# A change to a kernel

A Trainium2 kernel in Tile for eight cores. Each change is traced through the code before it is run; then its result is given, and at the end why.

## The inputs

From the reference program:

~~~python
kernel_name = 'mk_macaron_d1_jaxref_r8_b293f8'
~~~

The reference program's inputs, by name, type and shape, before any split over the cores:

~~~text
L0_attn_x: bfloat16 [2, 2048, 128]
L0_attn_rope_cos: bfloat16 [508, 4]
L0_attn_rope_sin: bfloat16 [508, 4]
L0_attn_wq: bfloat16 [128, 128]
L0_attn_wk: bfloat16 [128, 128]
L0_attn_wv: bfloat16 [128, 128]
L0_attn_wo: bfloat16 [128, 128]
L0_attn_q_norm_w: bfloat16 [8]
L0_attn_k_norm_w: bfloat16 [8]
L0_ffn_gate_w: bfloat16 [8, 128]
L0_ffn_w_gate: bfloat16 [8, 128, 176]
L0_ffn_w_up: bfloat16 [8, 128, 176]
L0_ffn_w_down: bfloat16 [8, 176, 128]
L0_ffn_sw_gate: bfloat16 [128, 176]
L0_ffn_sw_up: bfloat16 [128, 176]
L0_ffn_sw_down: bfloat16 [176, 128]
L0_ffn_shared_gate_w: bfloat16 [1, 128]
~~~

## The kernel

This version passes the check below.

~~~python
import math
import numpy as np
import ml_dtypes
import concourse.tile as tile
import concourse.bass as bass
from concourse import mybir
A = mybir.ActivationFunctionType
O = mybir.AluOpType
AX = mybir.AxisListType
BF = mybir.dt.bfloat16
F16 = mybir.dt.float16
F32 = mybir.dt.float32
I32 = mybir.dt.int32
GROUPS = [list(range(8))]
NCH = 13
SHIFT = 50.0
BG = 1.8
def input_shard_spec():
    return {}
def _selector():
    s = np.zeros((9, NCH * 128), np.float32)
    for i in range(1584):
        s[i // 176, i] = 1.0
    return s.astype(ml_dtypes.bfloat16)
def _rope_pad():
    t = np.zeros((64, 8), np.float32)
    t[:, 0:4] = 1.0
    return t.astype(ml_dtypes.bfloat16)
class Kern:
    def __init__(self, tc, ins, outs, cp, wp, pp):
        self.tc, self.nc, self.ins, self.out = tc, tc.nc, ins, outs[0]
        self.cp, self.wp, self.pp = cp, wp, pp
    def ps(self, tag, shape, dt, name):
        return self.pp.tile(shape, dt, name=name, tag=tag, bufs=3 if tag == "S" else 1)
    def consts(self):
        nc, cp, ins = self.nc, self.cp, self.ins
        self.x0 = []
        warm = cp.tile([128, 512], BF, name="pe_warm")
        nc.vector.memset(warm[:], 0.0)
        pw = self.ps("S", [128, 2, 512], F32, "pe_warm_out")
        for _ in range(20):
            nc.tensor.matmul(pw[:, 0, :], warm[:, 0:128], warm[:], start=True, stop=True)
        pid = nc.sync.partition_id()
        for h in range(2):
            xb = cp.tile([128, 2, 128], BF, name=f"xb{h}")
            x = ins["L0_attn_x"]
            nc.sync.dma_start(out=xb[0:64, 0, :], in_=x[h, bass.ds(pid * 64, 64), :])
            nc.sync.dma_start(out=xb[64:128, 0, :], in_=x[h, bass.ds(pid * 64 + 1536, 64), :])
            nc.sync.dma_start(out=xb[:, 1, :], in_=x[h, bass.ds(pid * 128 + 512, 128), :])
            self.x0.append(xb)
        ones = self.ones = cp.tile([128, 128], F32, name="ones")
        nc.gpsimd.memset(ones[:], 1.0)
        self.mhalf = cp.tile([128, 64], F32, name="mhalf")
        nc.gpsimd.memset(self.mhalf[:], -0.5)
        warm = cp.tile([128, 1], F32, name="warm")
        nc.scalar.activation(warm[:], ones[:, 0:1], A.Silu)
        self.id32 = cp.tile([128, 128], F32, name="id32")
        nc.gpsimd.affine_select(out=self.id32[:], in_=ones[:], compare_op=O.is_equal, fill=0.0, base=0,
                                pattern=[[-1, 128]], channel_multiplier=1)
        self.id16 = cp.tile([128, 128], F16, name="id16")
        nc.vector.tensor_copy(self.id16[:], self.id32[:])
        self.idb = cp.tile([128, 128], BF, name="idb")
        nc.vector.tensor_copy(self.idb[:], self.id32[:])
        gw = self.gw = cp.tile([9, 128], BF, name="gw")
        nc.scalar.dma_start(out=gw[0:8, :], in_=ins["L0_ffn_gate_w"][:, :])
        nc.scalar.dma_start(out=gw[8:9, :], in_=ins["L0_ffn_shared_gate_w"][:, :])
        self.wg = cp.tile([128, NCH * 128], BF, name="wg")
        self.wu = cp.tile([128, NCH * 128], BF, name="wu")
        for w, a, b in ((self.wg, "L0_ffn_w_gate", "L0_ffn_sw_gate"), (self.wu, "L0_ffn_w_up", "L0_ffn_sw_up")):
            eng = nc.scalar if w is self.wg else nc.sync
            eng.dma_start(out=w[:, 0:1408].rearrange("p (e i) -> p e i", e=8), in_=ins[a].rearrange("e h i -> h e i"))
            eng.dma_start(out=w[:, 1408:1584], in_=ins[b][:, :])
        self.sel = cp.tile([128, NCH * 128], BF, name="sel")
        nc.gpsimd.memset(self.sel[:], 0.0)
        selt = self.nc.inline_tensor(_selector(), name="selt")
        nc.gpsimd.dma_start(out=self.sel[0:9, :], in_=selt[:, :])
        self.wd = cp.tile([128, NCH, 128], BF, name="wd")
        nc.sync.dma_start(out=self.wd[:, 0:11, :], in_=ins["L0_ffn_w_down"].rearrange("e i h -> (e i) h").rearrange("(c p) h -> p c h", p=128))
        nc.scalar.dma_start(out=self.wd[:, 11, :], in_=ins["L0_ffn_sw_down"][0:128, :])
        nc.scalar.dma_start(out=self.wd[0:48, 12, :], in_=ins["L0_ffn_sw_down"][128:176, :])
        wraw = self.wraw = cp.tile([128, 4, 128], BF, name="wraw")
        for i, n in enumerate(("wq", "wk", "wv", "wo")):
            (nc.sync if i % 2 else nc.scalar).dma_start(out=wraw[:, i, :], in_=ins["L0_attn_" + n][:, :])
        nw = cp.tile([128, 2, 8], BF, name="nw")
        for i, n in enumerate(("q_norm_w", "k_norm_w")):
            nc.gpsimd.dma_start(out=nw[:, i, :], in_=ins["L0_attn_" + n][:].unsqueeze(0).broadcast_to([128, 8]))
        dram = self.nc.dram_tensor("rope_tab", [512, 8], BF)
        padt = self.nc.inline_tensor(_rope_pad(), name="rope_pad")
        nc.gpsimd.dma_start(out=dram[0:4, :], in_=padt[0:4, :])
        nc.gpsimd.dma_start(out=dram[4:512, 0:4], in_=ins["L0_attn_rope_cos"][:, :])
        nc.gpsimd.dma_start(out=dram[4:512, 4:8], in_=ins["L0_attn_rope_sin"][:, :])
        pidg = nc.gpsimd.partition_id()
        rb = cp.tile([128, 8], BF, name="rb")
        nc.gpsimd.dma_start(out=rb[0:64, :], in_=padt[:, :])
        nc.gpsimd.dma_start(out=rb[64:128, :], in_=dram[bass.ds(pidg * 64, 64), :])
        self.cos = cp.tile([128, 8], F32, name="cos")
        self.sin = cp.tile([128, 8], F32, name="sin")
        c4 = self.cos[:].rearrange("p (d two) -> p d two", two=2)
        s4 = self.sin[:].rearrange("p (d two) -> p d two", two=2)
        for i in range(2):
            nc.gpsimd.tensor_copy(c4[:, :, i], rb[:, 0:4])
        nc.gpsimd.tensor_scalar(s4[:, :, 0], rb[:, 4:8], -1.0, None, op0=O.mult)
        nc.gpsimd.tensor_copy(s4[:, :, 1], rb[:, 4:8])
        self.wqk = cp.tile([128, 2, 16, 8], F32, name="wqk")
        nc.vector.tensor_scalar(self.wqk[:, 0], nw[:, 0:1, :].broadcast_to([128, 16, 8]), 1.0 / math.sqrt(8.0), None, op0=O.mult)
        nc.vector.tensor_copy(self.wqk[:, 1], nw[:, 1:2, :].broadcast_to([128, 16, 8]))
        self.qtok, self.ktok, self.vown, self.kall, self.vall, self.kown = [], [], [], [], [], []
        for h in range(2):
            q = cp.tile([128, 2, 4, 4, 32], F16, name=f"qtok{h}")
            k = cp.tile([128, 2, 2, 4, 32], F16, name=f"ktok{h}")
            v = cp.tile([128, 2, 16, 9], F16, name=f"vown{h}")
            nc.gpsimd.memset(q[:], 0.0)
            nc.gpsimd.memset(k[:], 0.0)
            nc.gpsimd.memset(k[:, :, :, :, 16], 1.0)
            nc.gpsimd.memset(v[:, :, :, 8], 1.0)
            self.qtok.append(q)
            self.ktok.append(k)
            self.vown.append(v)
            self.kown.append(cp.tile([128, 2, 256], F16, name=f"kown{h}"))
            self.kall.append(cp.tile([128, 8, 2, 256], F16, name=f"kall{h}"))
            self.vall.append(cp.tile([128, 8, 2 * 16 * 9], F16, name=f"vall{h}"))
        self.cTs = [cp.tile([128, 256], F16, name=f"cT{i}") for i in range(2)]
        self.qz = [cp.tile([128, 4, 256], F16, name=f"qz{i}") for i in range(2)]
        for z in self.cTs + self.qz:
            nc.gpsimd.memset(z[:], 0.0)
        self.nc_ = 0
        self.hold = self.tail = False
    def prep_gate(self):
        nc, cp, gw = self.nc, self.cp, self.gw
        pt = self.ps("m", [128, 9], BF, "pt_gw")
        nc.tensor.transpose(pt[:], gw[:], self.idb[0:9, 0:9])
        self.gwT = cp.tile([128, 9], BF, name="gwT")
        nc.vector.tensor_copy(self.gwT[:, 0:8], pt[:, 0:8])
        nc.vector.tensor_scalar(self.gwT[:, 8:9], pt[:, 8:9], 0.5, None, op0=O.mult)
    def prep_weights(self):
        nc, cp, wraw = self.nc, self.cp, self.wraw
        pw = self.ps("m", [128, 4, 128], BF, "pt_w")
        for i in range(4):
            nc.tensor.transpose(pw[:, i, :], wraw[:, i, :], self.idb[:])
        self.wqkvo = cp.tile([128, 512], BF, name="wqkvo")
        nc.vector.tensor_copy(self.wqkvo[:], pw[:].rearrange("p a b -> p (a b)"))
    def rsqrt(self, x, scale, eps, n, pre):
        nc, wp = self.nc, self.wp
        v = wp.tile([128, n], F32, name=pre + "_rv", tag=f"rs_v{n}", bufs=2)
        nc.vector.tensor_scalar(v[:], x, scale, eps, op0=O.mult, op1=O.add)
        y = wp.tile([128, n], F32, name=pre + "_rs", tag=f"rs_y{n}", bufs=2)
        if n <= 2:
            nc.gpsimd.tensor_tensor(y[:], v[:], self.mhalf[:, 0:n], op=O.pow)
            return y
        sh = wp.tile([128, n], I32, name=pre + "_sh", tag=f"rs_sh{n}", bufs=2)
        nc.vector.tensor_scalar(sh[:], v[:].bitcast(I32), 1, None, op0=O.logical_shift_right)
        nc.vector.tensor_scalar(y[:].bitcast(I32), sh[:], -1.0, float(0x5F3759DF), op0=O.mult, op1=O.add)
        t = wp.tile([128, n], F32, name=pre + "_t", tag=f"rs_t{n}", bufs=2)
        for _ in range(2):
            nc.vector.tensor_tensor(t[:], y[:], y[:], op=O.mult)
            nc.vector.scalar_tensor_tensor(t[:], v[:], -0.5, t[:], op0=O.mult, op1=O.mult)
            nc.vector.scalar_tensor_tensor(y[:], t[:], 1.5, y[:], op0=O.add, op1=O.mult)
        return y
    def layernorm(self, x, pre, split):
        nc, wp = self.nc, self.wp
        st = wp.tile([128, 2, 6], F32, name=pre + "_st", tag="ln_st", bufs=2)
        mv = wp.tile([128, 2, 2], F32, name=pre + "_mv", tag="ln_mv", bufs=2)
        for j in range(2):
            nc.vector.bn_stats(st[:, j, :], x[:, j, :])
        for j in range(2):
            nc.vector.bn_aggr(mv[:, j, :], st[:, j, :])
        rs = self.rsqrt(mv[:, :, 1], 1.0, 1e-5, 2, pre)
        hi = wp.tile([128, 2, 128], F16, name=pre + "_hi", tag="ln_hi", bufs=2)
        if not split:
            for j in range(2):
                nc.vector.tensor_scalar(hi[:, j, :], x[:, j, :], mv[:, j, 0:1], rs[:, j:j + 1], op0=O.subtract, op1=O.mult)
            return hi, None
        xn = wp.tile([128, 2, 128], F32, name=pre + "_xn", tag="ln_xn", bufs=2)
        for j in range(2):
            nc.vector.tensor_scalar(xn[:, j, :], x[:, j, :], mv[:, j, 0:1], rs[:, j:j + 1], op0=O.subtract, op1=O.mult)
        nc.vector.tensor_copy(hi[:], xn[:])
        lo = wp.tile([128, 2, 128], F16, name=pre + "_lo", tag="ln_lo", bufs=2)
        nc.vector.tensor_tensor(lo[:], xn[:], hi[:], op=O.subtract)
        return hi, lo
    def ln_steps(self, x, pre, split, res):
        nc, wp = self.nc, self.wp
        g = nc.gpsimd
        st = wp.tile([128, 2, 6], F32, name=pre + "_st", tag="ln_st", bufs=2)
        mv = wp.tile([128, 2, 2], F32, name=pre + "_mv", tag="ln_mv", bufs=2)
        for j in range(2):
            nc.vector.bn_stats(st[:, j, :], x[:, j, :])
        yield 0.5
        for j in range(2):
            nc.vector.bn_aggr(mv[:, j, :], st[:, j, :])
        rs = self.rsqrt(mv[:, :, 1], 1.0, 1e-5, 2, pre)
        yield 1.0
        hi = wp.tile([128, 2, 128], F16, name=pre + "_hi", tag="ln_hi", bufs=2)
        if not split:
            for j in range(2):
                nc.vector.tensor_scalar(hi[:, j, :], x[:, j, :], mv[:, j, 0:1], rs[:, j:j + 1], op0=O.subtract, op1=O.mult)
            res.append((hi, None))
            yield 0.5
            return
        xn = wp.tile([128, 2, 128], F32, name=pre + "_xn", tag="ln_xn", bufs=2)
        for j in range(2):
            nc.vector.tensor_scalar(xn[:, j, :], x[:, j, :], mv[:, j, 0:1], rs[:, j:j + 1], op0=O.subtract, op1=O.mult)
        yield 0.5
        nc.vector.tensor_copy(hi[:], xn[:])
        lo = wp.tile([128, 2, 128], F16, name=pre + "_lo", tag="ln_lo", bufs=2)
        g.tensor_tensor(lo[:], xn[:], hi[:], op=O.subtract)
        res.append((hi, lo))
        yield 1.0
    def gating(self, lg, pre, bg):
        nc, wp = self.nc, self.wp
        e = nc.gpsimd if bg else nc.vector
        t8 = wp.tile([128, 2, 8], F32, name=pre + "_t8", tag="f_t8", bufs=2)
        for j in range(2):
            nc.vector.max(t8[:, j, :], lg[:, j, 0:8])
        yield 0.4
        nb = wp.tile([128, 2], F32, name=pre + "_nb", tag="f_nb", bufs=2)
        e.tensor_tensor(nb[:], t8[:, :, 0], t8[:, :, 1], op=O.add)
        e.tensor_scalar(nb[:], nb[:], -0.5, None, op0=O.mult)
        e.memset(t8[:, :, 2:8], 3.0e38)
        yield 0.7 * bg
        rp = wp.tile([128, 2, 8], F32, name=pre + "_rp", tag="f_rp", bufs=2)
        for j in range(2):
            nc.vector.match_replace(rp[:, j, :], t8[:, j, :], lg[:, j, 0:8], -3.0e38)
        mk = wp.tile([128, 2, 9], F32, name=pre + "_mk", tag="f_mk", bufs=2)
        nc.gpsimd.memset(mk[:], 1.0)
        nc.vector.tensor_tensor(mk[:, :, 0:8], rp[:], lg[:, :, 0:8], op=O.not_equal)
        th = wp.tile([128, 2, 9], F32, name=pre + "_th", tag="f_th", bufs=2)
        for j in range(2):
            nc.scalar.activation(th[:, j, 0:8], lg[:, j, 0:8], A.Tanh, bias=nb[:, j:j + 1], scale=1.0)
        nc.scalar.activation(th[:, :, 8], lg[:, :, 8], A.Tanh)
        yield 2.0 * bg
        yield 2.0 * bg
        c = wp.tile([128, 2, 9], F16, name=pre + "_c", tag="f_c", bufs=2)
        nc.vector.scalar_tensor_tensor(c[:], th[:], 1.0, mk[:], op0=O.add, op1=O.mult)
        yield 0.5
        pc = self.ps("m", [9, 256], F16, pre + "_pc")
        for j in range(2):
            nc.tensor.transpose(pc[:, j * 128:(j + 1) * 128], c[:, j, :], self.id16[:])
        self.cT = self.cTs[self.nc_ % 2]
        self.nc_ += 1
        nc.vector.tensor_copy(self.cT[0:9, :], pc[:])
        yield 0.5
    def spread(self, cT, pre):
        nc = self.nc
        d = nc.dram_tensor(pre + "_cd", [9, 256], F16)
        nc.sync.dma_start(out=d[:, :], in_=cT[0:9, :])
        cb = self.cp.tile([128, NCH, 256], F16, name=pre + "_cb")
        for e in range(9):
            a, end = 176 * e, 176 * e + 176
            while a < end:
                n = min(end, (a // 128 + 1) * 128) - a
                nc.sync.dma_start(out=cb[a % 128:a % 128 + n, a // 128, :], in_=d[e:e + 1, :].broadcast_to([n, 256]))
                a += n
        return cb
    def ffn(self, x, y, pre, bg):
        nc, wp = self.nc, self.wp
        if bg:
            res = []
            yield from self.ln_steps(x, pre, True, res)
            hi, lo = res[0]
        else:
            hi, lo = self.layernorm(x, pre, True)
        pt = self.ps("m", [128, 4, 128], F16, pre + "_pt")
        for j in range(2):
            nc.tensor.transpose(pt[:, j, :], hi[:, j, :], self.id16[:])
        xT = wp.tile([128, 4, 128], F16, name=pre + "_xT", tag="f_xT", bufs=2)
        if not bg:
            nc.vector.tensor_copy(xT[:, 0:2], pt[:, 0:2])
        for j in range(2):
            nc.tensor.transpose(pt[:, 2 + j, :], lo[:, j, :], self.id16[:])
        nc.vector.tensor_copy(xT[:, (0 if bg else 2):4], pt[:, (0 if bg else 2):4])
        xhT = xT[:, 0:2, :].rearrange("p a b -> p (a b)")
        yield 0.4
        pl = self.ps("m", [128, 2, 16], F32, pre + "_pl")
        for j in range(2):
            nc.tensor.matmul(pl[:, j, 0:9], xT[:, j, :], self.gwT[:], start=True, stop=False)
            nc.tensor.matmul(pl[:, j, 0:9], xT[:, 2 + j, :], self.gwT[:], start=False, stop=True)
        lg = wp.tile([128, 2, 9], F32, name=pre + "_lg", tag="f_lg", bufs=2)
        nc.vector.tensor_copy(lg[:], pl[:, :, 0:9])
        yield 0.3
        yield from self.gating(lg, pre, bg)
        cT = self.cT
        hh = wp.tile([128, NCH, 256], F16, name=pre + "_h", tag="f_h", bufs=2)
        if bg:
            cb = self.spread(cT, pre)
            for c0 in range(0, NCH, 2):
                n = min(2, NCH - c0)
                rows = 128 if n == 2 else 48
                def mm(w, rhs, name):
                    if self.tail:
                        p = self.ps("S", [128, 2, 512], F32, f"{pre}_{name}{c0}")[:, 0, :]
                        for i in range(n):
                            cc = c0 + i
                            nc.tensor.matmul(p[0:rows, i * 256:(i + 1) * 256], w[:, cc * 128:cc * 128 + rows], rhs, start=True, stop=True)
                        return p[0:rows, 0:n * 256]
                    p = self.ps("m", [128, 512], F32, f"{pre}_{name}{c0}")
                    for i in (*range(n), 0):
                        cc = c0 + i
                        nc.tensor.matmul(p[0:rows, i * 256:(i + 1) * 256], w[:, cc * 128:cc * 128 + rows], rhs, start=True, stop=True)
                    return p[0:rows, 0:n * 256]
                def tl(name):
                    return wp.tile([128, 512], F16, name=f"{pre}_{name}{c0}", tag="f_" + name, bufs=2)[0:rows, 0:n * 256]
                hv = hh[0:rows, c0:c0 + n, :].rearrange("p a b -> p (a b)")
                sg = tl("sgb")
                G = mm(self.wg, xhT, "g")
                if self.tail:
                    nc.scalar.activation(sg, G, A.Silu)
                    yield 0
                    U = mm(self.wu, xhT, "u")
                    nc.vector.tensor_tensor(hv, U, sg, op=O.mult)
                    yield 0
                    continue
                th = tl("th")
                nc.scalar.activation(th, G, A.Tanh, scale=0.5)
                nc.vector.scalar_tensor_tensor(sg, th, 1.0, G, op0=O.add, op1=O.mult)
                yield 1.6
                U = mm(self.wu, xhT, "u")
                nc.vector.scalar_tensor_tensor(hv, U, 0.5, sg, op0=O.mult, op1=O.mult)
                yield 1.5
            for c0 in range(0, NCH, 4):
                m = min(4, NCH - c0)
                rows = 128 if m == 4 else 48
                hv = hh[0:rows, c0:c0 + m, :]
                nc.vector.tensor_tensor(hv, hv, cb[0:rows, c0:c0 + m, :], op=O.mult)
                yield 0.3
        else:
            for c0 in range(0, NCH, 4):
                m = min(4, NCH - c0)
                cs = wp.tile([128, 4, 256], F16, name=f"{pre}_cs{c0}", tag="f_cs", bufs=2)
                for p0 in range(c0, c0 + m, 2):
                    n = min(2, NCH - p0)
                    rows = 128 if n == 2 else 48
                    gu = self.ps("S", [128, 2, 512], F32, f"{pre}_gu{p0}")
                    for a, w in ((0, self.wg), (1, self.wu)):
                        for i in range(n):
                            cc = p0 + i
                            nc.tensor.matmul(gu[0:rows, a, i * 256:(i + 1) * 256], w[:, cc * 128:cc * 128 + rows], xhT, start=True, stop=True)
                    sg = wp.tile([128, 512], F16, name=f"{pre}_sg{p0}", tag="f_sg", bufs=4)
                    nc.scalar.activation(sg[0:rows, 0:n * 256], gu[0:rows, 0, 0:n * 256], A.Silu)
                    hv = hh[0:rows, p0:p0 + n, :].rearrange("p a b -> p (a b)")
                    nc.vector.tensor_tensor(hv, gu[0:rows, 1, 0:n * 256], sg[0:rows, 0:n * 256], op=O.mult)
                    yield 0
                rows = 128 if m == 4 else 48
                CB = self.ps("S", [128, 2, 512], F32, f"{pre}_cb{c0}")
                cv = CB[:].rearrange("p a b -> p (a b)")
                for i in range(m):
                    cc = c0 + i
                    nc.tensor.matmul(cv[0:rows, i * 256:(i + 1) * 256], self.sel[:, cc * 128:cc * 128 + rows], cT[:], start=True, stop=True)
                nc.scalar.copy(cs[0:rows, 0:m].rearrange("p a b -> p (a b)"), cv[0:rows, 0:m * 256])
                hv = hh[0:rows, c0:c0 + m, :].rearrange("p a b -> p (a b)")
                nc.vector.tensor_tensor(hv, hv, cs[0:rows, 0:m].rearrange("p a b -> p (a b)"), op=O.mult)
                yield 0
        po = self.ps("m", [128, 2, 128], F32, pre + "_po")
        self.hold = True
        for j in range(2):
            for cc in range(NCH):
                rows = 128 if cc < 12 else 48
                nc.tensor.matmul(po[:, j, :], hh[0:rows, cc, j * 128:(j + 1) * 128], self.wd[0:rows, cc, :], start=(cc == 0), stop=(cc == NCH - 1))
                if cc in (4, 9) or (cc == NCH - 1 and not j):
                    yield 0.5 * bg
        nc.vector.scalar_tensor_tensor(y, po[:], 0.25, x[:], op0=O.mult, op1=O.add)
        self.hold = False
        yield 0.4
    def qkv(self, x, h, bg):
        nc, wp = self.nc, self.wp
        pre = f"a{h}"
        e = nc.gpsimd if bg else nc.vector
        if bg:
            res = []
            yield from self.ln_steps(x, pre, False, res)
            hi = res[0][0]
        else:
            hi, _ = self.layernorm(x, pre, False)
        pt = self.ps("m", [128, 2, 128], F16, pre + "_pt")
        for j in range(2):
            nc.tensor.transpose(pt[:, j, :], hi[:, j, :], self.id16[:])
        xT = wp.tile([128, 2, 128], F16, name=pre + "_xT", tag="a_xT", bufs=2)
        nc.vector.tensor_copy(xT[:], pt[:])
        yield 0.4
        sq = wp.tile([128, 2, 256], F32, name=pre + "_sq", tag="a_sq", bufs=1)
        if bg:
            raw = wp.tile([128, 2, 256], F32, name=pre + "_raw", tag="a_raw", bufs=1)
            for j in range(2):
                pj = self.ps("m", [128, 256], F32, f"{pre}_qk{j}")
                nc.tensor.matmul(pj[:], xT[:, j, :], self.wqkvo[:, 0:256], start=True, stop=True)
                nc.vector.tensor_copy(raw[:, j], pj[:])
                yield 0.4
            nc.gpsimd.tensor_tensor(sq[:], raw[:], raw[:], op=O.mult)
            pv = self.ps("m", [128, 2, 128], F32, f"{pre}_v")
            for j in range(2):
                nc.tensor.matmul(pv[:, j], xT[:, j, :], self.wqkvo[:, 256:384], start=True, stop=True)
            nc.vector.tensor_copy(self.vown[h][:, :, :, 0:8], pv[:].rearrange("p j (h d) -> p j h d", d=8))
            yield 1.5
            yield 1.5
            src = raw
        else:
            ps = [self.ps("m", [128, 512], F32, pre + "_qkv0"), self.ps("pv", [128, 512], F32, pre + "_qkv1")]
            for j in range(2):
                nc.tensor.matmul(ps[j][:, 0:384], xT[:, j, :], self.wqkvo[:, 0:384], start=True, stop=True)
            for j in range(2):
                nc.scalar.activation(sq[:, j], ps[j][:, 0:256], A.Square)
            for j in range(2):
                nc.scalar.copy(self.vown[h][:, j, :, 0:8], ps[j][:, 256:384].rearrange("p (h d) -> p h d", d=8))
            src = ps
        ss = wp.tile([128, 2, 32], F32, name=pre + "_ss", tag="a_ss", bufs=2)
        nc.vector.tensor_reduce(ss[:], sq[:].rearrange("p j (h d) -> p j h d", d=8), axis=AX.X, op=O.add)
        rs = self.rsqrt(ss[:].rearrange("p j h -> p (j h)"), 0.125, 1e-6, 64, pre)
        yield 1.0
        qn = wp.tile([128, 2, 32, 8], F32, name=pre + "_qn", tag="a_qn", bufs=1)
        for j in range(2):
            e.tensor_tensor(qn[:, j], (src[:, j] if bg else src[j][:, 0:256]).rearrange("p (h d) -> p h d", d=8),
                            rs[:, j * 32:(j + 1) * 32].unsqueeze(2).broadcast_to([128, 32, 8]), op=O.mult)
        w = self.wqk[:].rearrange("p a h d -> p (a h d)")
        for j in range(2):
            qf = qn[:, j].rearrange("p h d -> p (h d)")
            e.tensor_tensor(qf, qf, w, op=O.mult)
        t1 = wp.tile([128, 32, 8], F32, name=pre + "_t1", tag="a_t1", bufs=1)
        t2 = wp.tile([128, 32, 8], F32, name=pre + "_t2", tag="a_t2", bufs=1)
        e.tensor_tensor(t1[:], qn[:, 0], self.cos[:].unsqueeze(1).broadcast_to([128, 32, 8]), op=O.mult)
        for i in range(2):
            e.tensor_tensor(t2[:, :, i::2], qn[:, 0, :, 1 - i::2], self.sin[:, i::2].unsqueeze(1).broadcast_to([128, 32, 4]), op=O.mult)
        v5 = "p (a t g s) d -> p a t g (s d)"
        t1k, t2k = t1[:].rearrange(v5, a=2, t=2, g=4), t2[:].rearrange(v5, a=2, t=2, g=4)
        qk1 = qn[:, 1].rearrange(v5, a=2, t=2, g=4)
        nc.gpsimd.tensor_copy(self.ktok[h][:, 1, :, :, 0:16], qk1[:, 1])
        e.tensor_tensor(self.ktok[h][:, 0, :, :, 0:16], t1k[:, 1], t2k[:, 1], op=O.add)
        if bg:
            for _ in range(8):
                yield 1.6
        pk = self.ps("m", [128, 2, 256], F16, pre + "_pk")
        for t in range(2):
            for j in range(2):
                nc.tensor.transpose(pk[:, t, j * 128:(j + 1) * 128], self.ktok[h][:, j, t].rearrange("p g c -> p (g c)"), self.id16[:])
        nc.vector.tensor_copy(self.kown[h][:], pk[:])
        yield 0.4
        self.exchange(h)
        for hg in range(4):
            t, s = divmod(hg, 2)
            sl = slice(8 * s, 8 * s + 8)
            nc.gpsimd.tensor_copy(self.qtok[h][:, 1, hg, :, sl], qk1[:, 0, t, :, sl])
            e.tensor_tensor(self.qtok[h][:, 0, hg, :, sl], t1k[:, 0, t, :, sl], t2k[:, 0, t, :, sl], op=O.add)
        if bg:
            for _ in range(3):
                yield 1.6
    def qT(self, h, hg, name, pool, tag):
        nc = self.nc
        pq = self.ps("m", [128, 256], F16, f"{name}_pq")
        for j in range(2):
            nc.tensor.transpose(pq[:, j * 128:(j + 1) * 128], self.qtok[h][:, j, hg].rearrange("p g c -> p (g c)"), self.id16[:])
        t = pool.tile([128, 256], F16, name=name, tag=tag, bufs=8)
        nc.vector.tensor_copy(t[:], pq[:])
        return t
    def exchange(self, h):
        with self.tc.collective(replica_groups=GROUPS, shared_outs=[self.kall[h][:], self.vall[h][:]], sems=2) as cc:
            sk, sv = cc.sems
            n = cc.remote_dma_broadcast_einops(self.kall[h][:].rearrange("p r t k -> p r (t k)"), self.kown[h][:].rearrange("p t k -> p (t k)"), remote_sem=sk, repeat="R p f -> S p R f")
            m = cc.remote_dma_broadcast_einops(self.vall[h][:], self.vown[h][:].rearrange("p j h d -> p (j h d)"), remote_sem=sv, repeat="R p f -> S p R f")
            cc.wait_inc(sk, n, acquire=[self.kall[h][:]])
            cc.wait_inc(sv, m, acquire=[self.vall[h][:]])
    def max_hg(self, h, hg):
        nc = self.nc
        t = hg // 2
        mx = self.wp.tile([128, 2, 4], F32, name=f"mx{h}{hg}", tag="mx", bufs=3)
        q0 = self.qT(h, hg, f"q0{h}{hg}", self.wp, "q0")
        qz = self.qz[self.nz % 2]
        self.nz += 1
        for g in range(4):
            sl = slice(32 * g, 32 * g + 32)
            nc.gpsimd.tensor_copy(qz[sl, g, :], q0[sl, :])
        yield 0.8
        for g in range(4):
            pm = self.ps("m", [128, 8, 64], F32, f"pm{h}{hg}{g}")
            for n in (4, 8):
                nc.tensor.matmul(pm[:, 0:n], qz[:, g, 0:128], self.kall[h][:, 0:n, t, 64:128], start=True, stop=True)
            nc.vector.reduce_max(mx[:, 0, g:g + 1], pm[:].rearrange("p a b -> p (a b)"), axis=AX.X)
            yield 1.5
        pm = self.ps("m", [128, 4, 64], F32, f"pn{h}{hg}")
        for g in range(4):
            nc.tensor.matmul(pm[:, g], qz[:, g, 128:256], self.kall[h][:, 0, t, 64:128], start=True, stop=True)
        nc.vector.tensor_reduce(mx[:, 1, :], pm[:], axis=AX.X, op=O.max)
        yield 0.9
        nc.vector.tensor_scalar(self.qtok[h][:, :, hg, :, 16], mx[:], -1.0, -SHIFT, op0=O.mult, op1=O.add)
        yield 0.3
        self.qt[h, hg] = self.qT(h, hg, f"qT{h}{hg}", self.wp, "qT")
        yield 0.35
    def finish_hg(self, h, hg):
        nc, wp = self.nc, self.wp
        t, s = divmod(hg, 2)
        ot = wp.tile([128, 256], F32, name=f"ot{h}{hg}", tag="t_ot", bufs=2)
        nc.vector.tensor_copy(ot[:], self.pv[:])
        yield 0.35
        pot = self.ps("m", [128, 2, 4, 32], F32, f"pot{h}{hg}")
        for j in range(2):
            nc.tensor.transpose(pot[:, j].rearrange("p g c -> p (g c)"), ot[:, j * 128:(j + 1) * 128], self.id32[:])
        rl = self.rl[:, h, hg]
        nc.vector.reciprocal(rl, pot[:, :, :, 8])
        nc.vector.tensor_tensor(self.at[h][:, :, t, :, s, :], pot[:, :, :, 0:8], rl.unsqueeze(3).broadcast_to([128, 2, 4, 8]), op=O.mult)
        yield 0.5
    def project(self, h):
        nc, wp = self.nc, self.wp
        pa = self.ps("m", [128, 2, 128], F16, f"pa{h}")
        for j in range(2):
            nc.tensor.transpose(pa[:, j, :], self.at[h][:, j].rearrange("p t g s d -> p (t g s d)"), self.id16[:])
        aT = wp.tile([128, 2, 128], F16, name=f"aT{h}", tag="t_aT", bufs=2)
        nc.vector.tensor_copy(aT[:], pa[:])
        yield 0.4
        pw = self.ps("m", [128, 2, 128], F32, f"pw{h}")
        for j in range(2):
            nc.tensor.matmul(pw[:, j, :], aT[:, j, :], self.wqkvo[:, 384:512], start=True, stop=True)
        nc.vector.tensor_tensor(self.x2[h][:], pw[:], self.x1[h][:], op=O.add)
        yield 0.4
    def scores(self, h, hg, r):
        nc = self.nc
        t = hg // 2
        qT = self.qt[h, hg]
        S = [self.ps("S", [128, 2, 512], F32, f"S{h}{hg}{r}{sp}") for sp in range(2)]
        for j in range(2):
            for g in range(4):
                nc.tensor.matmul(S[g // 2][:, g % 2, j * 256:(j + 1) * 256], self.kall[h][32 * g:32 * g + 32, r, t, j * 128:(j + 1) * 128],
                                 qT[32 * g:32 * g + 32, :], start=True, stop=True, tile_position=(32 * g, 0))
        return S
    def exps(self, h, hg, r, S):
        P = []
        for sp in range(2):
            p = self.wp.tile([128, 2, 512], BF, name=f"P{h}{hg}{r}{sp}", tag="P", bufs=6)
            self.nc.scalar.activation(p[:], S[sp][:], A.Exp)
            P.append(p)
        return P
    def values(self, h, hg, r, P):
        t, s = divmod(hg, 2)
        v = self.vall[h][:, r, :].rearrange("p (j h d) -> p j h d", j=2, d=9)
        for j in range(2):
            for g in range(4):
                self.nc.tensor.matmul(self.pv[32 * g:32 * g + 9, :], v[:, j, 8 * t + 2 * g + s, :], P[g // 2][:, g % 2, j * 256:(j + 1) * 256],
                                      start=(r == 0 and j == 0), stop=(r == 7 and j == 1), tile_position=(0, 32 * g))
    def attention(self, bg):
        seq = [(h, hg, r) for h in range(2) for hg in range(4) for r in range(8)]
        S = self.scores(*seq[0])
        prev, left = None, 0.0
        for i, (h, hg, r) in enumerate(seq):
            left = min(left + BG, BG)
            P = self.exps(h, hg, r, S)
            if i + 1 < len(seq):
                n = seq[i + 1]
                while (n[0], n[1]) not in self.qt:
                    next(bg)
                S = self.scores(*n)
            fin = prev is not None and prev[2] == 7
            if left > 0 and not fin:
                left -= next(bg, 9.0)
            if prev is not None:
                self.values(*prev)
                if fin:
                    while self.hold:
                        next(bg)
                    run(self.finish_hg(prev[0], prev[1]))
                    self.finished.add(prev[0:2])
                    left = 0.0
            prev = (h, hg, r, P)
            while left >= 0.6:
                left -= next(bg, 9.0)
        self.values(*prev)
        while self.hold:
            next(bg)
        run(self.finish_hg(1, 3))
    def attention_exact(self, h):
        nc, wp = self.nc, self.wp
        for hg in range(4):
            nc.vector.memset(self.qtok[h][:, :, hg, :, 16], 0.0)
            q0 = self.qT(h, hg, f"qX{h}{hg}", wp, "q0")
            em = wp.tile([128, 2, 2, 4], F32, name=f"em{h}{hg}", tag="em", bufs=2)
            for g in range(4):
                for j in range(2):
                    for p in range(2):
                        pm = self.ps("S", [128, 2, 512], F32, f"em{h}{hg}{g}{j}{p}")
                        for i in range(2):
                            r0 = 4 * p + 2 * i
                            nc.tensor.matmul(pm[:, i, :], q0[32 * g:32 * g + 32, 128 * j:128 * j + 128],
                                             self.kall[h][32 * g:32 * g + 32, r0:r0 + 2, hg // 2, :], start=True, stop=True, tile_position=(32 * g, 0))
                        nc.vector.reduce_max(em[:, p, j, g:g + 1], pm[:].rearrange("p a b -> p (a b)"), axis=AX.X)
            nc.vector.tensor_tensor(em[:, 0], em[:, 0], em[:, 1], op=O.max)
            nc.vector.tensor_scalar(self.qtok[h][:, :, hg, :, 16], em[:, 0], -1.0, None, op0=O.mult)
            self.qt[h, hg] = self.qT(h, hg, f"qE{h}{hg}", self.wp, "qT")
            for r in range(8):
                self.values(h, hg, r, self.exps(h, hg, r, self.scores(h, hg, r)))
            for _ in self.finish_hg(h, hg):
                pass
    def check(self):
        nc, cp = self.nc, self.cp
        rl = self.rl[:].rearrange("p a b c d -> p (a b c d)")
        ok = cp.tile([128, 64], F32, name="ok")
        nc.vector.tensor_scalar(ok[:], rl, 1.0e-36, None, op0=O.is_ge)
        nc.vector.scalar_tensor_tensor(ok[:], rl, 1.0e25, ok[:], op0=O.is_le, op1=O.mult)
        cnt = cp.tile([128, 1], F32, name="okc")
        nc.vector.reduce_sum(cnt[:], ok[:], axis=AX.X)
        pc = self.ps("m", [1, 1], F32, "okp")
        nc.tensor.matmul(pc[:], cnt[:], self.ones[:, 0:1], start=True, stop=True)
        bad = cp.tile([1, 1], I32, name="bad")
        nc.vector.tensor_scalar(bad[:], pc[:], -1.0, 8192.0, op0=O.mult, op1=O.add)
        return nc.values_load(bad[0:1, 0:1], min_val=0, max_val=8192)
    def chain(self, *gens):
        for g in gens:
            yield from g
    def output(self):
        nc = self.nc
        ya = self.cp.tile([128, 8, 512], BF, name="yall")
        with self.tc.collective(replica_groups=GROUPS, shared_outs=[ya[:]], sems=1) as cc:
            (s,) = cc.sems
            n = cc.remote_dma_broadcast_einops(ya[:], self.y[:].rearrange("p h j c -> p (h j c)"), remote_sem=s, repeat="R p f -> S p R f")
            cc.wait_inc(s, n, acquire=[ya[:]])
        yv = ya[:].rearrange("p r (h j c) -> p r h j c", h=2, j=2)
        for h in range(2):
            o = self.out[h]
            (nc.sync, nc.scalar)[h].dma_start(out=o[512:1536].rearrange("(r p) c -> p r c", p=128), in_=yv[:, :, h, 1, :])
            (nc.scalar, nc.sync)[h].dma_start(out=o[0:512].rearrange("(r p) c -> p r c", p=64), in_=yv[0:64, :, h, 0, :])
            nc.gpsimd.dma_start(out=o[1536:2048].rearrange("(r p) c -> p r c", p=64), in_=yv[64:128, :, h, 0, :])
def run(g):
    for _ in g:
        pass
def kernel(tc, ins, outs):
    with tc.sbuf_pool(name="cp", bufs=1) as cp, tc.sbuf_pool(name="wp", bufs=2) as wp, tc.psum_pool(name="pp", bufs=1) as pp:
        k = Kern(tc, ins, outs, cp, wp, pp)
        k.qt, k.nz, k.finished = {}, 0, set()
        k.at = [cp.tile([128, 2, 2, 4, 2, 8], F16, name=f"at{h}") for h in range(2)]
        k.x1 = [cp.tile([128, 2, 128], F32, name=f"x1{h}") for h in range(2)]
        k.x2 = [cp.tile([128, 2, 128], F32, name=f"x2{h}") for h in range(2)]
        k.y = cp.tile([128, 2, 2, 128], BF, name="yb")
        k.rl = cp.tile([128, 2, 4, 2, 4], F32, name="rl")
        k.consts()
        k.prep_gate()
        E = mybir.EngineType
        def fa():
            yield from k.ffn(k.x0[0], k.x1[0][:], "f10", False)
            k.prep_weights()
            yield from k.qkv(k.x1[0], 0, False)
        def fb():
            yield from k.ffn(k.x0[1], k.x1[1][:], "f11", False)
            yield from k.qkv(k.x1[1], 1, False)
        ga, gb = fa(), fb()
        for _ in range(8):
            next(ga)
        for _ in range(8):
            next(ga)
            next(gb)
        run(ga)
        for _ in range(12):
            next(gb)
        gm = k.max_hg(0, 0)
        next(gm)
        for _ in gb:
            next(gm, None)
        run(gm)
        k.pv = k.ps("pv", [128, 256], F32, "pv")
        nc = tc.nc
        nc.vector.memset(k.pv[:], 0.0)
        def work():
            for hg in (1, 2, 3):
                yield from k.max_hg(0, hg)
            for hg in range(4):
                yield from k.max_hg(1, hg)
            while (0, 3) not in k.finished:
                yield 9.0
            yield from k.project(0)
            yield from k.ffn(k.x2[0], k.y[:, 0], "f20", True)
        bg = work()
        with tc.manual_schedule(engines={E.PE, E.Activation, E.DVE}):
            k.attention(bg)
        k.tail = True
        gt = k.chain(k.project(1), k.ffn(k.x2[1], k.y[:, 1], "f21", False))
        for _ in range(10):
            next(gt)
            for _ in range(2):
                next(bg, None)
        run(bg)
        run(gt)
        bad = k.check()
        with tc.If(bad != 0):
            for h in range(2):
                k.attention_exact(h)
                run(k.project(h))
                run(k.ffn(k.x2[h], k.y[:, h], f"g2{h}", False))
        k.output()
~~~

## The check

Each version is built for the chip and then run in the instruction-level simulator with its race detector on. The run must end, and the outputs must be finite and agree with the reference within bounds. A version can fail by a data race, a semaphore race, a deadlock, NaN or inf, wrong values, a read of memory that it has not written, or a refusal by the build. The simulator fills memory that was never written with NaN and refuses most reads of bytes that still belong to an earlier tile. Tile gives a tile its slot at its first write; tiles of one tag take their slots in the order in which the code first writes them, while other ready work may be reordered; a deadlock over slots is found when the kernel is built.

## Change 1, to the kernel above

~~~diff
--- before.py
+++ after.py
@@ -35,7 +35,7 @@
     def consts(self):
         nc, cp, ins = self.nc, self.cp, self.ins
         self.x0 = []
-        warm = cp.tile([128, 512], BF, name="pe_warm")
+        warm = self.pewarm = cp.tile([128, 512], BF, name="pe_warm")
         nc.vector.memset(warm[:], 0.0)
         pw = self.ps("S", [128, 2, 512], F32, "pe_warm_out")
         for _ in range(20):
@@ -104,6 +104,12 @@
         self.wqk = cp.tile([128, 2, 16, 8], F32, name="wqk")
         nc.vector.tensor_scalar(self.wqk[:, 0], nw[:, 0:1, :].broadcast_to([128, 16, 8]), 1.0 / math.sqrt(8.0), None, op0=O.mult)
         nc.vector.tensor_copy(self.wqk[:, 1], nw[:, 1:2, :].broadcast_to([128, 16, 8]))
+        self.wcos = cp.tile([128, 2, 16, 8], F32, name="wcos")
+        self.wsin = cp.tile([128, 2, 16, 8], F32, name="wsin")
+        for a in range(2):
+            nc.gpsimd.tensor_tensor(self.wcos[:, a], self.wqk[:, a], self.cos[:].unsqueeze(1).broadcast_to([128, 16, 8]), op=O.mult)
+            for i in range(2):
+                nc.gpsimd.tensor_tensor(self.wsin[:, a, :, i::2], self.wqk[:, a, :, 1 - i::2], self.sin[:, i::2].unsqueeze(1).broadcast_to([128, 16, 4]), op=O.mult)
         self.qtok, self.ktok, self.vown, self.kall, self.vall, self.kown = [], [], [], [], [], []
         for h in range(2):
             q = cp.tile([128, 2, 4, 4, 32], F16, name=f"qtok{h}")
@@ -139,12 +145,12 @@
             nc.tensor.transpose(pw[:, i, :], wraw[:, i, :], self.idb[:])
         self.wqkvo = cp.tile([128, 512], BF, name="wqkvo")
         nc.vector.tensor_copy(self.wqkvo[:], pw[:].rearrange("p a b -> p (a b)"))
-    def rsqrt(self, x, scale, eps, n, pre):
+    def rsqrt(self, x, scale, eps, n, pre, power=False):
         nc, wp = self.nc, self.wp
         v = wp.tile([128, n], F32, name=pre + "_rv", tag=f"rs_v{n}", bufs=2)
         nc.vector.tensor_scalar(v[:], x, scale, eps, op0=O.mult, op1=O.add)
         y = wp.tile([128, n], F32, name=pre + "_rs", tag=f"rs_y{n}", bufs=2)
-        if n <= 2:
+        if power:
             nc.gpsimd.tensor_tensor(y[:], v[:], self.mhalf[:, 0:n], op=O.pow)
             return y
         sh = wp.tile([128, n], I32, name=pre + "_sh", tag=f"rs_sh{n}", bufs=2)
@@ -164,7 +170,7 @@
             nc.vector.bn_stats(st[:, j, :], x[:, j, :])
         for j in range(2):
             nc.vector.bn_aggr(mv[:, j, :], st[:, j, :])
-        rs = self.rsqrt(mv[:, :, 1], 1.0, 1e-5, 2, pre)
+        rs = self.rsqrt(mv[:, :, 1], 1.0, 1e-5, 2, pre, not pre.startswith("f1"))
         hi = wp.tile([128, 2, 128], F16, name=pre + "_hi", tag="ln_hi", bufs=2)
         if not split:
             for j in range(2):
@@ -187,7 +193,7 @@
         yield 0.5
         for j in range(2):
             nc.vector.bn_aggr(mv[:, j, :], st[:, j, :])
-        rs = self.rsqrt(mv[:, :, 1], 1.0, 1e-5, 2, pre)
+        rs = self.rsqrt(mv[:, :, 1], 1.0, 1e-5, 2, pre, True)
         yield 1.0
         hi = wp.tile([128, 2, 128], F16, name=pre + "_hi", tag="ln_hi", bufs=2)
         if not split:
@@ -349,7 +355,7 @@
                 hv = hh[0:rows, c0:c0 + m, :].rearrange("p a b -> p (a b)")
                 nc.vector.tensor_tensor(hv, hv, cs[0:rows, 0:m].rearrange("p a b -> p (a b)"), op=O.mult)
                 yield 0
-        po = self.ps("m", [128, 2, 128], F32, pre + "_po")
+        po = self.ps("pv" if bg and self.tail else "m", [128, 2, 128], F32, pre + "_po")
         self.hold = True
         for j in range(2):
             for cc in range(NCH):
@@ -360,87 +366,61 @@
         nc.vector.scalar_tensor_tensor(y, po[:], 0.25, x[:], op0=O.mult, op1=O.add)
         self.hold = False
         yield 0.4
-    def qkv(self, x, h, bg):
-        nc, wp = self.nc, self.wp
+    def qkv(self, x, h):
+        nc, wp, e = self.nc, self.wp, self.nc.vector
         pre = f"a{h}"
-        e = nc.gpsimd if bg else nc.vector
-        if bg:
-            res = []
-            yield from self.ln_steps(x, pre, False, res)
-            hi = res[0][0]
-        else:
-            hi, _ = self.layernorm(x, pre, False)
+        hi, _ = self.layernorm(x, pre, False)
         pt = self.ps("m", [128, 2, 128], F16, pre + "_pt")
         for j in range(2):
             nc.tensor.transpose(pt[:, j, :], hi[:, j, :], self.id16[:])
         xT = wp.tile([128, 2, 128], F16, name=pre + "_xT", tag="a_xT", bufs=2)
         nc.vector.tensor_copy(xT[:], pt[:])
-        yield 0.4
+        yield
+        ps = [self.ps("m", [128, 512], F32, pre + "_qkv0"), self.ps("pv", [128, 512], F32, pre + "_qkv1")]
+        for j in range(2):
+            nc.tensor.matmul(ps[j][:, 0:384], xT[:, j, :], self.wqkvo[:, 0:384], start=True, stop=True)
+        raw = wp.tile([128, 2, 256], F32, name=pre + "_raw", tag="a_raw", bufs=1)
         sq = wp.tile([128, 2, 256], F32, name=pre + "_sq", tag="a_sq", bufs=1)
-        if bg:
-            raw = wp.tile([128, 2, 256], F32, name=pre + "_raw", tag="a_raw", bufs=1)
-            for j in range(2):
-                pj = self.ps("m", [128, 256], F32, f"{pre}_qk{j}")
-                nc.tensor.matmul(pj[:], xT[:, j, :], self.wqkvo[:, 0:256], start=True, stop=True)
-                nc.vector.tensor_copy(raw[:, j], pj[:])
-                yield 0.4
-            nc.gpsimd.tensor_tensor(sq[:], raw[:], raw[:], op=O.mult)
-            pv = self.ps("m", [128, 2, 128], F32, f"{pre}_v")
-            for j in range(2):
-                nc.tensor.matmul(pv[:, j], xT[:, j, :], self.wqkvo[:, 256:384], start=True, stop=True)
-            nc.vector.tensor_copy(self.vown[h][:, :, :, 0:8], pv[:].rearrange("p j (h d) -> p j h d", d=8))
-            yield 1.5
-            yield 1.5
-            src = raw
-        else:
-            ps = [self.ps("m", [128, 512], F32, pre + "_qkv0"), self.ps("pv", [128, 512], F32, pre + "_qkv1")]
-            for j in range(2):
-                nc.tensor.matmul(ps[j][:, 0:384], xT[:, j, :], self.wqkvo[:, 0:384], start=True, stop=True)
-            for j in range(2):
-                nc.scalar.activation(sq[:, j], ps[j][:, 0:256], A.Square)
-            for j in range(2):
-                nc.scalar.copy(self.vown[h][:, j, :, 0:8], ps[j][:, 256:384].rearrange("p (h d) -> p h d", d=8))
-            src = ps
-        ss = wp.tile([128, 2, 32], F32, name=pre + "_ss", tag="a_ss", bufs=2)
-        nc.vector.tensor_reduce(ss[:], sq[:].rearrange("p j (h d) -> p j h d", d=8), axis=AX.X, op=O.add)
-        rs = self.rsqrt(ss[:].rearrange("p j h -> p (j h)"), 0.125, 1e-6, 64, pre)
-        yield 1.0
-        qn = wp.tile([128, 2, 32, 8], F32, name=pre + "_qn", tag="a_qn", bufs=1)
-        for j in range(2):
-            e.tensor_tensor(qn[:, j], (src[:, j] if bg else src[j][:, 0:256]).rearrange("p (h d) -> p h d", d=8),
-                            rs[:, j * 32:(j + 1) * 32].unsqueeze(2).broadcast_to([128, 32, 8]), op=O.mult)
-        w = self.wqk[:].rearrange("p a h d -> p (a h d)")
-        for j in range(2):
-            qf = qn[:, j].rearrange("p h d -> p (h d)")
-            e.tensor_tensor(qf, qf, w, op=O.mult)
-        t1 = wp.tile([128, 32, 8], F32, name=pre + "_t1", tag="a_t1", bufs=1)
-        t2 = wp.tile([128, 32, 8], F32, name=pre + "_t2", tag="a_t2", bufs=1)
-        e.tensor_tensor(t1[:], qn[:, 0], self.cos[:].unsqueeze(1).broadcast_to([128, 32, 8]), op=O.mult)
-        for i in range(2):
-            e.tensor_tensor(t2[:, :, i::2], qn[:, 0, :, 1 - i::2], self.sin[:, i::2].unsqueeze(1).broadcast_to([128, 32, 4]), op=O.mult)
-        v5 = "p (a t g s) d -> p a t g (s d)"
-        t1k, t2k = t1[:].rearrange(v5, a=2, t=2, g=4), t2[:].rearrange(v5, a=2, t=2, g=4)
-        qk1 = qn[:, 1].rearrange(v5, a=2, t=2, g=4)
-        nc.gpsimd.tensor_copy(self.ktok[h][:, 1, :, :, 0:16], qk1[:, 1])
-        e.tensor_tensor(self.ktok[h][:, 0, :, :, 0:16], t1k[:, 1], t2k[:, 1], op=O.add)
-        if bg:
-            for _ in range(8):
-                yield 1.6
-        pk = self.ps("m", [128, 2, 256], F16, pre + "_pk")
-        for t in range(2):
-            for j in range(2):
-                nc.tensor.transpose(pk[:, t, j * 128:(j + 1) * 128], self.ktok[h][:, j, t].rearrange("p g c -> p (g c)"), self.id16[:])
-        nc.vector.tensor_copy(self.kown[h][:], pk[:])
-        yield 0.4
-        self.exchange(h)
-        for hg in range(4):
-            t, s = divmod(hg, 2)
-            sl = slice(8 * s, 8 * s + 8)
-            nc.gpsimd.tensor_copy(self.qtok[h][:, 1, hg, :, sl], qk1[:, 0, t, :, sl])
-            e.tensor_tensor(self.qtok[h][:, 0, hg, :, sl], t1k[:, 0, t, :, sl], t2k[:, 0, t, :, sl], op=O.add)
-        if bg:
-            for _ in range(3):
-                yield 1.6
+        for j in range(2):
+            nc.scalar.activation(sq[:, j, 128:256], ps[j][:, 128:256], A.Square)
+        for j in range(2):
+            nc.scalar.copy(raw[:, j], ps[j][:, 0:256])
+        for j in range(2):
+            nc.scalar.copy(self.vown[h][:, j, :, 0:8], ps[j][:, 256:384].rearrange("p (h d) -> p h d", d=8))
+        nc.scalar.activation(sq[:, :, 0:128], raw[:, :, 0:128], A.Square)
+        v5 = "p (t g s) d -> p t g (s d)"
+        for a in (1, 0):
+            p = f"{pre}{a}"
+            ss = wp.tile([128, 2, 16], F32, name=p + "_ss", tag="a_ss", bufs=2)
+            nc.vector.tensor_reduce(ss[:], sq[:, :, 128 * a:128 * a + 128].rearrange("p j (h d) -> p j h d", d=8), axis=AX.X, op=O.add)
+            rs = self.rsqrt(ss[:].rearrange("p j h -> p (j h)"), 0.125, 1e-6, 32, p)
+            qn = wp.tile([128, 32, 8], F32, name=p + "_qn", tag="a_qn", bufs=2)
+            src = raw[:, :, 128 * a:128 * a + 128].rearrange("p j (h d) -> p j h d", d=8)
+            e.tensor_tensor(qn[:].rearrange("p (j h) d -> p j h d", j=2), src, rs[:].rearrange("p (j h) -> p j h", j=2).unsqueeze(3).broadcast_to([128, 2, 16, 8]), op=O.mult)
+            t1 = wp.tile([128, 16, 8], F32, name=p + "_t1", tag="a_t1", bufs=2)
+            t2 = wp.tile([128, 16, 8], F32, name=p + "_t2", tag="a_t2", bufs=2)
+            e.tensor_tensor(t1[:], qn[:, 0:16], self.wcos[:, a], op=O.mult)
+            for i in range(2):
+                e.tensor_tensor(t2[:, :, i::2], qn[:, 0:16, 1 - i::2], self.wsin[:, a, :, i::2], op=O.mult)
+            t1v, t2v = t1[:].rearrange(v5, t=2, g=4), t2[:].rearrange(v5, t=2, g=4)
+            if a:
+                e.tensor_tensor(self.ktok[h][:, 0, :, :, 0:16], t1v, t2v, op=O.add)
+                e.tensor_tensor(self.ktok[h][:, 1, :, :, 0:16], qn[:, 16:32].rearrange(v5, t=2, g=4), self.wqk[:, 1].rearrange(v5, t=2, g=4), op=O.mult)
+                pk = self.ps("m", [128, 2, 256], F16, pre + "_pk")
+                for t in range(2):
+                    for j in range(2):
+                        nc.tensor.transpose(pk[:, t, j * 128:(j + 1) * 128], self.ktok[h][:, j, t].rearrange("p g c -> p (g c)"), self.id16[:])
+                nc.vector.tensor_copy(self.kown[h][:], pk[:])
+                self.exchange(h)
+            else:
+                w = self.wqk[:, 0].rearrange(v5, t=2, g=4)
+                q1 = qn[:, 16:32].rearrange(v5, t=2, g=4)
+                for hg in range(4):
+                    t, s = divmod(hg, 2)
+                    sl = slice(8 * s, 8 * s + 8)
+                    e.tensor_tensor(self.qtok[h][:, 0, hg, :, sl], t1v[:, t, :, sl], t2v[:, t, :, sl], op=O.add)
+                    nc.gpsimd.tensor_tensor(self.qtok[h][:, 1, hg, :, sl], q1[:, t, :, sl], w[:, t, :, sl], op=O.mult)
+            yield
     def qT(self, h, hg, name, pool, tag):
         nc = self.nc
         pq = self.ps("m", [128, 256], F16, f"{name}_pq")
@@ -631,10 +611,10 @@
         def fa():
             yield from k.ffn(k.x0[0], k.x1[0][:], "f10", False)
             k.prep_weights()
-            yield from k.qkv(k.x1[0], 0, False)
+            yield from k.qkv(k.x1[0], 0)
         def fb():
             yield from k.ffn(k.x0[1], k.x1[1][:], "f11", False)
-            yield from k.qkv(k.x1[1], 1, False)
+            yield from k.qkv(k.x1[1], 1)
         ga, gb = fa(), fb()
         for _ in range(8):
             next(ga)
@@ -642,13 +622,10 @@
             next(ga)
             next(gb)
         run(ga)
-        for _ in range(12):
+        for _ in range(14):
             next(gb)
-        gm = k.max_hg(0, 0)
-        next(gm)
-        for _ in gb:
-            next(gm, None)
-        run(gm)
+        run(k.max_hg(0, 0))
+        run(gb)
         k.pv = k.ps("pv", [128, 256], F32, "pv")
         nc = tc.nc
         nc.vector.memset(k.pv[:], 0.0)
@@ -665,15 +642,21 @@
         with tc.manual_schedule(engines={E.PE, E.Activation, E.DVE}):
             k.attention(bg)
         k.tail = True
-        gt = k.chain(k.project(1), k.ffn(k.x2[1], k.y[:, 1], "f21", False))
-        for _ in range(10):
+        bad = k.check()
+        run(k.project(1))
+        wp_out = k.ps("S", [128, 2, 512], F32, "pe_warm_tail")
+        for _ in range(8):
+            nc.tensor.matmul(wp_out[:, 0, :], k.pewarm[:, 0:128], k.pewarm[:], start=True, stop=True)
+        gt = k.ffn(k.x2[1], k.y[:, 1], "f21", False)
+        for _ in range(8):
             next(gt)
             for _ in range(2):
                 next(bg, None)
         run(bg)
         run(gt)
-        bad = k.check()
         with tc.If(bad != 0):
+            k.pv = k.ps("pv", [128, 256], F32, "pvx")
+            nc.vector.memset(k.pv[:], 0.0)
             for h in range(2):
                 k.attention_exact(h)
                 run(k.project(h))
~~~

### Trace

1. The hunks in order.
 - `self.pewarm` keeps a reference to the 1 KiB `pe_warm` tile.
 - `wcos` and `wsin` are new cp tiles, [128,2,16,8] F32, filled on GpSimd.
 - `rsqrt` selects the pow form by a flag instead of by `n <= 2`.
 - `layernorm` passes the flag unless `pre` starts with "f1"; `ln_steps` always passes it.
 - `po` takes PSUM tag "pv" when `bg and self.tail`.
 - `qkv` is rewritten: K first, then Q. It uses tags a_raw, a_sq, a_ss, a_qn, a_t1, a_t2, m and pv.
 - Startup: 14 `next(gb)`, then the whole `max_hg(0,0)`, then `run(gb)`.
 - Tail: `check` moves forward, `project(1)` runs alone, eight warm matmuls go to an "S" tile, and 8 interleaved trips replace 10.
 - The If block gets a new `k.pv` with a memset.

2. Tag of `pe_warm`. Could the later `warm = cp.tile([128, 1], ..., name="warm")` take its slot? In this bufs=1 pool `qtok0` and `qtok1` are both made through variable `q` and stay live together, so slots go by the given name. "pe_warm" and "warm" differ. It is written by `nc.vector.memset(warm[:], 0.0)` before any read.

3. Folded rope tables. The old value was (qn·w)·cos plus, for pair element i, (qn[1-i]·w[1-i])·sin[i]. `wcos[:, a]` is w·cos, and `wsin[..., i::2]` is `wqk[..., 1 - i::2]` times `sin[:, i::2]`. For i=0, even outputs take odd w and even sin; i=1 is the mirror. Together the two trips cover all 8 elements. `wqk`, `cos` and `sin` are all written above these lines. All operands are SBUF, which GpSimd can reach. The algebra agrees.

4. `rsqrt`, n=2 on VectorE for f10 and f11. `x` is `mv[:, :, 1]`, shape [128,2]; `sh`, `t` and `y` are [128,2]. The seed with two Newton steps leaves roughly 5e-6 relative error, a common factor on each token's row. Top-two order within a token is kept apart from rounding. In `qkv`, n=32 leaves the flag False, so `mhalf` (64 wide) is only read with n=2.

5. `qkv` shapes. `ps[j]` columns 0:128 are q, 128:256 k, 256:384 v. `sq[:, j, 128:256]` comes from PSUM by Square; `sq[:, :, 0:128]` comes from `raw`. Both halves are written before the reductions. `a=1`: `ss` is [128,2,16] and its flat view is 32 wide. `qn` is [128,32,8] with rows 0:16 for j=0 and 16:32 for j=1. `src` and the broadcast `rs` are both [128,2,16,8]. Then `t1v` is [128,2,4,16], matching `ktok[h][:, 0, :, :, 0:16]`. The j=1 half is `qn[:, 16:32]` times `wqk[:, 1]`, the same weight as before. `a=0`: `w` is `wqk[:, 0]`, which holds the 1/sqrt(8), and each hg fills columns 8s..8s+7. The first (hg=0: t=0,s=0), middle (hg=2: t=1,s=0) and last (hg=3: t=1,s=1) trips match the old slices. VectorE has no instruction here with two PSUM inputs, since `raw` is SBUF.

6. PSUM inside `qkv`. "m" and "pv" are taken together, and both are last read by the ACT copies into `vown`. `pk` is the next "m" tile, first written after those reads in the code, with no yield between. K transposes read `ktok` after both its halves are traced; column 16 and the zeros come from `consts`. `exchange(h)` follows the `kown` copy, and `vown` is filled by then.

7. Startup count. An ffn with bg=False yields 2 + 6 (gating) = 8, then 3+3+3+2 = 11, giving 19; then `po` yields at j=0 cc=4, 9, 12 (20, 21, 22), at j=1 cc=4, 9, and the last is 25. `gb` has 8 + 14 = 22 nexts, so it stops with `f11_po` open in tag "m" (bufs 1). Then `max_hg(0,0)` makes `pq` in "m". Does this lock? `po` already holds its slot from j=0. Its remaining 13 matmuls read `hh` and `wd`, and its evacuation writes `x1`; none needs anything of `max_hg`. This region lies outside `manual_schedule`, so these ready instructions can go ahead of the blocked transpose. After that `pq` takes the slot, then each `pm`, then the second `pq`, then `a1_pt`, in code order. There is no cycle.

8. Inputs of `max_hg(0,0)`: `qtok[0]` and `kall[0]` are complete in the trace because `run(ga)` ended. The exchange of h=1 waits on nothing that in turn waits for it. `k.pv` is allocated after `run(gb)`, so `a1_qkv1` in "pv" has all its readers traced.

9. Tail, "pv" tag. The last access of the old `k.pv` is `ot` in `finish_hg(1, 3)`. A `po` of f20 opened in the tail takes the bank after that release. If f20 opened `po` before the tail it took "m", and `while self.hold: next(bg)` closes it before `check` makes `okp` in "m". Other bg tiles in "m" are read before their yields. Two accumulation groups of `po` run j=0 fully, then j=1, on one bank, so the second clear damages no open sum.

10. `self.cT` is shared. Can f20 and f21 swap it? Eight nexts take f21 to the yield just after `self.cT = ...`, and `run(bg)` comes before f21 reads it. A swap needs f20 to take its local `cT` only in that gap. The h=0 work is done by trip 32. Max work of 7 × 8.35 at about 1.5 per trip ends near trip 40 to 45, and f20 needs about 11 units to pass gating, near trip 50 to 55 of 64. Hence f20 is past it, holding its own local `cT`; f21 gets its own.

11. Tail buffers. f_h, f_xT, ln_hi and ln_lo have 2 slots for two live ffns. The warm tile in "S" is written and not read, so it frees after its eighth matmul. `check` reads `rl`, whose 64 columns are all written after `finish_hg(1, 3)`; `project(1)` and the ffns do not write `rl`.

12. If block. Would the old `k.pv` be stale, its bank given to `po`? `k.pv = k.ps("pv", ..., "pvx")` closes that. `memset` gives rows 9..31 of each quadrant a value before `ot` copies all 128 rows. The g2 ffns have bg False and use "m".

13. Space: about +2 KiB for the tables and +2 KiB for `a_raw`; other qkv tags keep or lose bytes. The sum is near 145 KiB of 208. PSUM stays 6+1+1 banks.

14. Weighing. No step leaves a fault. The riskiest accesses are the "m" tile taken while `f11_po` is open, closed by its remaining matmuls being independent and free to move, and the reuse of "pv", closed by the reallocation with `nc.vector.memset(k.pv[:], 0.0)`. The forecast is a pass, with residual doubt on the early `values_load` and slot order.

Verdict before the run: it passes the check (chance of passing: 84 in 100).

### Result

The version passed the check.

## Why change 1 passed

A near version deadlocked:

~~~text
concourse.bass_interp.DeadlockException: Deadlock detected!
Tile f20_po_2810 (needed by I-2811, InstMatmult from kernel.py::363) is waiting for a slot of tag 'pv' of pool 'pp' (bufs=1); all of that tag's slots are held by pv_830.
If the tiles on a line above must be live at the same time, raise bufs= for their tag or give some of them another tag.
Core 0, ins I-2812, InstMatmult from kernel.py::363 deadlocked waiting for instruction I-2811, InstMatmult from kernel.py::363 to start in instruction I-2812
Core 0, ins I-2813, InstMatmult from kernel.py::363 deadlocked waiting for instruction I-2812, InstMatmult from kernel.py::363 to start in instruction I-2813
[cut]
~~~

From that version to this one:

~~~diff
--- before.py
+++ after.py
@@ -656,4 +656,6 @@
         run(gt)
         with tc.If(bad != 0):
+            k.pv = k.ps("pv", [128, 256], F32, "pvx")
+            nc.vector.memset(k.pv[:], 0.0)
             for h in range(2):
                 k.attention_exact(h)
~~~

The place that could most easily have broken is the single "pv" bank. The change sends the output of f20, the one ffn run with `bg` True, there when `po` is opened in the tail: `po = self.ps("pv" if bg and self.tail else "m", ...)`. But `attention_exact`, traced later inside `tc.If(bad != 0)`, still uses `self.pv` in `values` and `finish_hg`. A tile is released only after all its accessors. With the old `k.pv` still named in the arm, its last accessor is inside the `tc.If` block, which is scheduled as one unit and also rewrites `k.y[:, 0]` behind f20's own write from `f20_po`, so `f20_po` can never get the slot.

The near version shows this: "Tile f20_po_2810 ... is waiting for a slot of tag 'pv' ... (bufs=1); all of that tag's slots are held by pv_830". The only lines that differ are `k.pv = k.ps("pv", [128, 256], F32, "pvx")` and its memset. With them, the arm uses a new tile. The old one's last reader is then the copy to `ot` in `finish_hg(1, 3)`, so pv, `f20_po` and pvx follow one another through the slot. The rule comes from the message, with Tile's release after all accessors.

The memset also writes the rows that `values` leaves out, since each matmul covers only `32 * g:32 * g + 9` while `ot` copies all 128. It therefore also keeps the fallback from reading unwritten bytes (not run: no run leaves it out alone).

On a chip. No chip run of this version is shown, and a pass in the simulator leaves that open.

The trace in hindsight. The forecast was right. Steps 9 and 12 decided it, but only in part. Step 9 ends the old tile at `finish_hg(1, 3)`, true only because of the rebinding. Step 12 names the danger as "its bank given to `po`", a stale tile; in fact the old tile would keep the bank and `po` would wait for ever.

Step 13 holds in its "+2 KiB for `a_raw`": the tile is [128,2,256] F32, 2 KiB, and the old code made it only with bg True, a case never traced, so it is growth.

Recounted and sound: 25 ffn yields, 8 + 14 = 22 nexts, 64 `rl` columns. Step 10's trip numbers are estimates by the yield costs. The pass settles the doubts on the early `values_load` and the slot order at `f11_po` in the simulator.

To carry over. When a change lends a one-slot tag to another tile, look for every later use of the old handle, conditional arms included: one such use keeps the slot held, and it deadlocks the new tile if it in turn needs work that comes behind the new tile; one cure, as here, is that the arm allocates its own.
